# A change to a kernel

A Trainium2 kernel in raw Bass. Each change is traced through the code before it is run; then its result is given, and at the end why.

## The inputs

From the reference program:

~~~python
kernel_name = 'mk_seq_preln_d2_jaxref_r8_a792a7'
~~~

The reference program's inputs, by name, type and shape:

~~~text
L0_attn_x: float32 [16, 256, 128]
L0_attn_time_decay: float32 [128]
L0_attn_time_first: float32 [128]
L0_attn_time_shift: float32 [1, 1, 128]
L0_attn_Wk: float32 [128, 128]
L0_attn_Wv: float32 [128, 128]
L0_attn_Wr: float32 [128, 128]
L0_attn_Wck: float32 [512, 128]
L0_attn_Wcv: float32 [128, 512]
L0_attn_Wcr: float32 [128, 128]
L0_attn_ln1_w: float32 [128]
L0_attn_ln1_b: float32 [128]
L0_attn_ln2_w: float32 [128]
L0_attn_ln2_b: float32 [128]
L0_ffn_w1_w: float32 [512, 128]
L0_ffn_w1_s: float32 [512]
L0_ffn_w2_w: float32 [512, 128]
L0_ffn_w2_s: float32 [512]
L0_ffn_h1_w: float32 [512, 512]
L0_ffn_h1_s: float32 [512]
L0_ffn_h2_w: float32 [512, 512]
L0_ffn_h2_s: float32 [512]
L0_ffn_w3_w: float32 [128, 512]
L0_ffn_w3_s: float32 [128]
L1_attn_Wq: float32 [128, 1024]
L1_attn_Wk: float32 [128, 1024]
L1_attn_Wv: float32 [128, 1024]
L1_attn_Wo: float32 [1024, 128]
L1_attn_bo: float32 [128]
L1_ffn_Wqkv: float32 [6, 128, 3072]
L1_ffn_q_scale: float32 [6, 64]
L1_ffn_k_scale: float32 [6, 64]
L1_ffn_Wo: float32 [6, 1024, 128]
L1_ffn_ln_g: float32 [6, 128]
L1_ffn_ln_b: float32 [6, 128]
L1_ffn_W1: float32 [6, 128, 682]
L1_ffn_b1: float32 [6, 682]
L1_ffn_W2: float32 [6, 341, 128]
L1_ffn_b2: float32 [6, 128]
~~~

## The kernel

This version passes the check below. Parts that the changes do not touch are left out, as marked.

~~~python
import concourse.bass as bass
from concourse import mybir
from contextlib import ExitStack
F32 = mybir.dt.float32
F32R = mybir.dt.float32r
BF16 = mybir.dt.bfloat16
ACT = mybir.ActivationFunctionType
ALU = mybir.AluOpType
AXX = mybir.AxisListType.X
P = 128
C = 128
SEQS, T = 16, 256
NT = SEQS * T // P
TPS = T // P
H, DH = 16, 64
PAIRS = H // 2
INNER = H * DH
HID = 512
HB = HID // P
LAYERS = 6
WIN = 32
NW = T // WIN
WPT = P // WIN
FF = int(C * 4 * 2 / 3)
FBLK = [min(P, FF - c * P) for c in range(-(-FF // P))]
EPS = 1e-5
MASKED = -1.0e30
EXP_SET = "natural_log_exp_and_others"
class Chain:
    def __init__(self, eng, sem, per_step, step):
        self.eng, self.sem, self.base, self.per_step, self.n = eng, sem, step * per_step, per_step, 0
    def __call__(self, ins):
        self.n += 1
        ins.then_inc(self.sem, 1)
        self.eng.wait_ge(self.sem, self.base + self.n)
    def end(self):
        assert self.n == self.per_step, (self.n, self.per_step)
LOADS_A, LOADS_B, LOADS_C, LOADS_CONST, CONSTS = 3, 4, 5, 6, 6
PHASES = 4
def build(nc, dram, out):
    ctx = ExitStack()
    with ctx:
        def sb(name, shape, dt=F32):
            return ctx.enter_context(nc.sbuf_tensor(name, shape, dt))
        def sem(name):
            return ctx.enter_context(nc.semaphore(name))
        psum = ctx.enter_context(nc.psum_tensor("bank", [P, 8, 512], F32))
        bank = [psum[:, i, :] for i in range(8)]
# ... lines 49 to 60 left out
        wqk_stage = sb("wqk_stage", [P, 2 * INNER])
        wqk_split = sb("wqk_split", [P, 2, 2, 2 * INNER], F32R)
        x_split = sb("x_split", [P, 2, T], F32R)
        w1 = sb("w1", [P, 2 * FF])
        w2 = sb("w2", [P, len(FBLK), C])
# ... lines 66 to 68 left out
        ARENA = 29920
        arena = sb("arena", [P, ARENA])
        class Local:
            def __init__(self):
                self.at = 0
            def __call__(self, *shape):
                n = 1
                for s in shape:
                    n *= s
                v = arena[:, self.at:self.at + n]
                self.at += n
                assert self.at <= ARENA, self.at
                names = " ".join("abcd"[i] for i in range(len(shape)))
                if len(shape) > 1:
                    v = v.rearrange(f"p ({names}) -> p {names}", **{"abcd"[i]: s for i, s in enumerate(shape)})
                return v
# ... lines 85 to 100 left out
        def end_phase(eng, k):
            eng.drain().then_inc(phase_end, 1)
            eng.wait_ge(phase_end, 4 * k)
# ... lines 104 to 111 left out
        def rsqrt_step(link, v, y, w):
            link(nc.vector.tensor_tensor(w, y, y, ALU.mult))
            link(nc.vector.scalar_tensor_tensor(w, w, -0.5, v, ALU.mult, ALU.mult))
            link(nc.vector.scalar_tensor_tensor(y, w, 1.5, y, ALU.add, ALU.mult))
        LANES, UT = 2, 4
        UN = UT * P
        SA = NT // (UT * LANES)
        la = Local()
        la.at = weights.at
        def lanes(*shape):
            return [la(*shape) for _ in range(LANES)]
# ... lines 123 to 134 left out
        def flat(v):
            return v.rearrange("p a b -> p (a b)")
        def seqs(v):
            return v.rearrange("p (s t) -> p s t", s=2)
# ... lines 139 to 148 left out
        def phase_a_vector_start(dve):
            dve.wait_ge(loaded_a, LOADS_A * 16)
            for i in range(LANES):
                nc.vector.tensor_copy(a_h[i][:, :, 0], cols_a[:, 0:1].to_broadcast([P, 2])).then_inc(a_fixed, 1)
                nc.vector.memset(a_m[i][:, :, 0], 0.0).then_inc(a_fixed, 1)
                nc.vector.memset(a_bs[i][:, :, 0], 1.0).then_inc(a_fixed, 1)
                nc.vector.memset(a_aa[i][:, :, 0], 0.0).then_inc(a_fixed, 1)
                nc.vector.memset(a_w[i], 0.0).then_inc(a_x_done, 1)
            dve.wait_ge(a_fixed, 4 * LANES)
            dve.wait_ge(a_x_done, LANES)
# ... lines 159 to 161 left out
            def tiles(i, t):
                return x_all[:, bass.ds((LANES * step + i) * UT + t, 1), :].rearrange("p a c -> p (a c)")
            def stats(src, i):
                for t in range(UT):
                    ins = nc.vector.bn_stats(a_st[i][:, t, :], src(t))
                link(ins)
                nc.vector.memset(a_w[i], 0.0)
                for t in range(UT):
                    ins = nc.vector.bn_aggr(a_mv[i][:, t, :], a_st[i][:, t, :])
                link(ins)
            def normalise(dst, src, i):
                rsqrt_step(link, a_var[i], a_y[i], a_w[i])
                for t in range(UT):
                    last = nc.vector.tensor_scalar(dst[:, t, :], src(t), a_mv[i][:, t, 0:1], a_y[i][:, t:t + 1],
                                                   ALU.subtract, ALU.mult)
                return last
# ... lines 178 to 250 left out
        A_LINKS = 32
# ... lines 252 to 254 left out
            def rstd(i):
                link(nc.scalar.activation(a_y[i], a_var[i], ACT.Ln))
                return nc.scalar.activation(a_y[i], a_y[i], ACT.Exp, scale=-0.5)
# ... lines 258 to 306 left out
        def phase_a_gpsimd_steps(pool, step):
            n = LANES * step + 1
            link = Chain(pool, a_pool_chain, 2 * LANES, step)
            for i in range(LANES):
                pool.wait_ge(a_er_plus, n + i)
                pool.wait_ge(a_e, n + i)
                link(nc.gpsimd.tensor_tensor(a_g[i], a_e1[i], a_e2[i], ALU.add))
                link(nc.gpsimd.tensor_tensor(a_er[i], a_er[i], a_g[i], ALU.mult))
                nc.gpsimd.tensor_tensor(a_e2[i], a_e2[i], a_v[i], ALU.mult).then_inc(a_den, 1)
            link.end()
        def phase_a_tensor_steps(pe, step):
            n = LANES * step + 1
            def transposes(dst, src):
                for t in range(UT):
                    last = nc.tensor.transpose(dst[:, t * P:(t + 1) * P], src(t), ident[:, :])
                return last
# ... lines 323 to 327 left out
            for i in range(LANES):
                pe.wait_ge(a_xxx_ready, n + i)
                for j, dst in enumerate((bK, bV, bT0)):
                    last = nc.tensor.matmul(dst[i][:, :], wa[:, j * C:(j + 1) * C], flat(a_xxx[i]), start=True, stop=True)
                last.then_inc(a_kvr, 1)
            for i in range(LANES):
# ... lines 334 to 338 left out
            for i in range(LANES):
                pe.wait_ge(a_xxx2, n + i)
                nc.tensor.matmul(bT0[i][:, :], wa[:, 3 * C:4 * C], flat(a_xxx[i]), start=True, stop=True).then_inc(a_cr, 1)
            for c in range(HB):
                for i in range(LANES):
                    if c >= 2:
                        pe.wait_ge(a_rk_ready, HB * LANES * step + (c - 2) * LANES + i + 1)
                    dst = (bV, bT1)[c % 2][i]
                    nc.tensor.matmul(dst[:, :], wa[:, (4 + c) * C:(5 + c) * C], flat(a_xxx[i]), start=True, stop=True)\
                        .then_inc(a_ck, 1)
            for c in range(HB):
# ... lines 350 to 357 left out
        SB_ = NT // UT
# ... lines 359 to 371 left out
        def scale_b(layer, c):
            return cols_b[:, layer * HB + c:layer * HB + c + 1]
        def normalise_b(u):
            for t in range(UT):
                last = nc.vector.tensor_scalar(
                    b_xn[:, t, :], x_all[:, bass.ds(u * UT + t, 1), :].rearrange("p a c -> p (a c)"),
                    b_mv[:, bass.ds(u * UT + t, 1), 0], b_y[:, bass.ds(u * UT + t, 1)], ALU.subtract, ALU.mult)
            last.then_inc(b_xn_ready, 1)
# ... lines 380 to 431 left out
        def phase_b_tensor(pe):
            def transpose_tokens():
                for t in range(UT):
                    last = nc.tensor.transpose(bank[6][:, t * P:(t + 1) * P], b_xn[:, t, :], ident[:, :])
                last.then_inc(b_xtp, 1)
# ... lines 437 to 439 left out
            with pe.Fori(0, SB_) as u:
                pe.wait_ge(b_xt_ready, u + 1)
                for c in range(HB):
                    if c >= 2:
                        pe.wait_ge(b_h_ready, HB * u + c - 1)
                    nc.tensor.matmul(bank[c % 2][:, :], wb1[:, c * P:(c + 1) * P], b_xt, start=True, stop=True)
                    nc.tensor.matmul(bank[2 + c % 2][:, :], wb1[:, HID + c * P:HID + (c + 1) * P], b_xt,
                                     start=True, stop=True).then_inc(b_up, 1)
                for layer in range(2):
                    if layer == 0:
# ... lines 450 to 471 left out
        TURNS = PAIRS
        LAST_C = SEQS * TURNS
# ... lines 474 to 490 left out
        QSCALE = float(DH) ** -0.5
        TURNED = ((wqt_c, c_wq, QSCALE), (wkt_c, c_wk, 1.0), (wvt_c, c_wv, 1.0))
        UNITS = 14
        V_TURNS = {2: 0, 3: 1, 4: 2, 5: 3}
        OUT_TURN, XT_TURN = 1, 6
        def head_products(pe, left, right, ready, done, base, first_bank=5):
            for g in range(4):
                if g >= 2:
                    pe.wait_ge(done, base + g - 1)
                d = g % 2 * DH
                for j in range(4):
                    a = 4 * (g // 2) + j
                    last = nc.tensor.matmul(bank[first_bank + g % 2][:, j * P:(j + 1) * P], left[d:d + DH, a, :],
                                            right[d:d + DH, a, :], start=True, stop=True)
                last.then_inc(ready, 1)
        def unit(n, left, t, second):
            index = 0
            for u in range(t + 1):
                if left > 0 and (u < t or second):
                    index += 1
                if u < t and has_second(n, left, u):
                    index += 1
            if isinstance(n, int) and n == 0:
                return index
            return n * UNITS - 1 - (1 if left == 0 else 0) + index
        def has_second(n, left, t):
            if t == OUT_TURN:
                return not (isinstance(n, int) and n == 0)
            return left > 0 and t in V_TURNS or left > 1 and t == XT_TURN
        def score_bank(g, hd):
            return bank[2 * (g % 2) + hd]
        def prob_bank(hd):
            return bank[4 + hd]
        def wait_past(eng, s, count):
            if not (isinstance(count, int) and count < 1):
                eng.wait_ge(s, count)
        def sequences_c(eng, turns):
            for s in range(2):
                turns(s, s, 2)
            with eng.Fori(1, SEQS // 2 - 1) as two:
                for s in range(2):
                    turns(two * 2 + s, s, 2)
            for s in range(2):
                turns(SEQS - 2 + s, s, 1 - s)
        def phase_c_vector(dve):
# ... lines 536 to 546 left out
            def normalise(m):
                tile = (m & (SEQS - 1)) * TPS
                for t in range(TPS):
                    last = nc.vector.tensor_scalar(
                        c_xn[:, t, :], x_all[:, bass.ds(tile + t, 1), :].rearrange("p a c -> p (a c)"),
                        c_mv[:, bass.ds(tile + t, 1), 0], c_y[:, bass.ds(tile + t, 1)], ALU.subtract, ALU.mult)
                last.then_inc(c_xn_ready, 1)
            def maximum(g, r):
                for hd in range(2):
                    dve.wait_ge(c_s, 2 * g + hd + 1)
                    last = nc.vector.tensor_reduce(out=c_nm[:, r, hd, :], in_=score_bank(r, hd)[:, :].rearrange("p (j k) -> p j k", j=TPS),
                                                   op=ALU.max, axis=AXX, negate=True)
                last.then_inc(c_max, 1)
            def probabilities(g, r):
                dve.wait_ge(c_exp, g + 1)
                nc.vector.reciprocal(c_inv[:, r, :, :], c_sum[:, r, :, :]).then_inc(c_recip, 1)
                dve.wait_ge(c_recip, g + 1)
                for hd in range(2):
                    for j in range(TPS):
                        last = nc.vector.tensor_scalar(c_e[:, r, hd, j, :], c_e[:, r, hd, j, :], c_inv[:, r, hd, j:j + 1], None, ALU.mult)
                last.then_inc(c_prob, 1)
            def read_probabilities(g, r):
                dve.wait_ge(c_tp, 2 * g + 2)
                wait_past(dve, c_pv, g - 1)
                nc.vector.tensor_copy(c_pt[:, r, 1, :, :], prob_bank(1)[:, :].rearrange("p (k q) -> p k q", k=TPS)).then_inc(c_pt1, 1)
            def read_v(into, v, source):
                k, half = v // 2, v % 2
                return nc.vector.tensor_copy(into[:, k, half * 512:(half + 1) * 512], source[:, :])
            def residual(n, unit):
                dve.wait_ge(c_unit, unit + 1)
                xs = x_all[:, bass.ds(n * TPS, TPS), :]
                nc.vector.tensor_tensor(xs, xs, bank[7][:, 0:TPS * C].rearrange("p (j c) -> p j c", j=TPS), ALU.add).then_inc(c_free, 1)
# ... lines 579 to 592 left out
            def sequence_turns(n, s, left):
                for t in range(TURNS):
# ... lines 595 to 600 left out
                    if t == OUT_TURN and has_second(n, left, t):
                        residual(n - 1, unit(n, left, t, True))
                    if t in V_TURNS and left > 0:
                        dve.wait_ge(c_unit, unit(n, left, t, True) + 1)
                        read_v(c_v[1 - s], V_TURNS[t], bank[7]).then_inc(c_free, 1)
                    if t == XT_TURN - 3 and left > 1:
                        if isinstance(n, int) and n == 0:
                            dve.wait_ge(c_xtp, 2)
                        else:
                            dve.wait_ge(c_unit, unit(n - 1, 2, XT_TURN, True) + 1)
                        normalise(n + 2)
            sequences_c(dve, sequence_turns)
            residual(SEQS - 1, unit(SEQS - 1, 0, OUT_TURN, True) + 1)
            dve.wait_ge(c_free, unit(SEQS - 1, 0, OUT_TURN, True) + 2)
        def phase_c_scalar(act):
            act.wait_ge(c_fixed, 1)
# ... lines 617 to 619 left out
            def exponentials(g, r):
                act.wait_ge(c_max, g + 1)
                wait_past(act, c_tp, 2 * g - 2)
                for hd in range(2):
                    for j in range(TPS):
                        last = nc.scalar.activation(c_e[:, r, hd, j, :], score_bank(r, hd)[:, j * T:(j + 1) * T], ACT.Exp,
                                                    bias=c_nm[:, r, hd, j:j + 1], accum_out=c_sum[:, r, hd, j:j + 1])
                last.then_inc(c_exp, 1)
            def read_probabilities(g, r):
                act.wait_ge(c_tp, 2 * g + 1)
                wait_past(act, c_pv, g - 1)
                nc.scalar.activation(c_pt[:, r, 0, :, :], prob_bank(0)[:, :].rearrange("p (k q) -> p k q", k=TPS), ACT.Copy)\
                    .then_inc(c_pt0, 1)
            def read_outputs(g, into, a):
                act.wait_ge(c_pv, g + 1)
                nc.scalar.activation(into[:, a, :], bank[6][:, 0:T], ACT.Copy).then_inc(c_o_ready, 1)
            def read_qk(into, a, source):
                return nc.scalar.activation(into[:, a, :, :], source[:, :].rearrange("p (m t) -> p m t", m=2), ACT.Copy)
# ... lines 638 to 649 left out
            def sequence_turns(n, s, left):
                for t in range(TURNS):
# ... lines 652 to 662 left out
                    if t == XT_TURN and left > 1:
                        act.wait_ge(c_unit, unit(n, left, t, True) + 1)
                        nc.scalar.activation(c_xt[:, s, :], bank[7][:, 0:T], ACT.Copy).then_inc(c_free, 1)
            sequences_c(act, sequence_turns)
            read_outputs(LAST_C - 1, c_ot[1], TURNS - 1)
        def phase_c_tensor(pe):
# ... lines 669 to 674 left out
            def transpose_tokens(m, into):
                pe.wait_ge(c_xn_ready, m + 1)
                for t in range(TPS):
                    last = nc.tensor.transpose(into[:, t * P:(t + 1) * P], c_xn[:, t, :], ident[:, :])
                return last
            def queries_keys(into, par, a):
                for m, w in enumerate((c_wq, c_wk)):
                    last = nc.tensor.matmul(into[:, m * T:(m + 1) * T], w[:, a * P:(a + 1) * P], c_xt[:, par, :], start=True, stop=True)
                return last
            def values(into, par, v):
                k, half = v // 2, v % 2
                return nc.tensor.matmul(into[:, :], c_xt[:, par, k * P:(k + 1) * P], c_wv[:, half * 512:(half + 1) * 512],
                                        start=True, stop=True)
            def scores(g, r, par, a):
                wait_past(pe, c_exp, g - 1)
                for j in range(TPS):
                    for hd in range(2):
                        rows = slice(hd * DH, (hd + 1) * DH)
                        last = nc.tensor.matmul(score_bank(r, hd)[:, j * T:(j + 1) * T], c_qk[par][rows, a, 0, j * P:(j + 1) * P],
                                                c_qk[par][rows, a, 1, :], start=True, stop=True)
                        if j == TPS - 1:
                            last.then_inc(c_s, 1)
            def turn_probabilities(g, r):
                pe.wait_ge(c_prob, g + 1)
                for hd in range(2):
                    wait_past(pe, (c_pt0, c_pt1)[hd], g)
                    for k in range(TPS):
                        for j in range(TPS):
                            last = nc.tensor.transpose(prob_bank(hd)[:, k * T + j * P:k * T + (j + 1) * P],
                                                       c_e[:, r, hd, j, k * P:(k + 1) * P], ident[:, :])
                    last.then_inc(c_tp, 1)
            def attend(g, r, par, a):
                pe.wait_ge(c_pt0, g + 1)
                pe.wait_ge(c_pt1, g + 1)
                wait_past(pe, c_o_ready, g)
                for k in range(TPS):
                    for hd in range(2):
                        h = 2 * a + hd
                        last = nc.tensor.matmul(bank[6][hd * DH:(hd + 1) * DH, 0:T], c_v[par][:, k, h * DH:(h + 1) * DH],
                                                c_pt[:, r, hd, k, :], start=(k == 0), stop=(k == TPS - 1), skip_group_check=True,
                                                tile_position=(0, hd * DH))
                last.then_inc(c_pv, 1)
            def output(n, par):
                pe.wait_ge(c_o_ready, TURNS * (n + 1))
                for j in range(TPS):
                    for a in range(PAIRS):
                        nc.tensor.matmul(bank[7][:, j * C:(j + 1) * C], c_ot[par][:, a, j * P:(j + 1) * P], wo_c[:, a, :],
                                         start=(a == 0), stop=False)
                    last = nc.tensor.matmul(bank[7][:, j * C:(j + 1) * C], ones_row[:, :], bo[:, :], start=False, stop=True)
                return last
            for m in range(2):
# ... lines 726 to 744 left out
            def sequence_turns(n, s, left):
                for t in range(TURNS):
# ... lines 747 to 762 left out
                    if has_second(n, left, t):
                        pe.wait_ge(c_free, unit(n, left, t, True))
                        if t == OUT_TURN:
                            output(n - 1, 1 - s).then_inc(c_unit, 1)
# ... lines 767 to 770 left out
            sequences_c(pe, sequence_turns)
            pe.wait_ge(c_free, unit(SEQS - 1, 0, OUT_TURN, True) + 1)
            output(SEQS - 1, 1).then_inc(c_unit, 1)
        ld = Local()
        LAST = LAYERS * SEQS - 1
        QUADS = H // 4
        d_xs = ld(TPS, C)
        d_xt = [ld(T) for _ in range(2)]
        d_raw = [ld(2 * H, DH) for _ in range(TPS)]
        d_rot = [ld(2 * H, DH) for _ in range(TPS)]
        d_sq, d_t2 = ld(2 * H, DH), ld(2 * H, DH)
# ... lines 782 to 798 left out
        NF = len(FBLK)
# ... lines 800 to 808 left out
        LOADS_FF = 5
        back = [sem(f"d_back{g}") for g in range(4)]
        KEEP = NT // len(back)
        x_kept = Local()(NT, C)
        ZEROS = 6
        def at_least(eng, s, count):
            if not (isinstance(count, int) and count < 1):
                eng.wait_ge(s, count)
        def slot_of(n, s):
            return SLOTS0 + SLOTS * n + s
        def read(eng, n, s):
            eng.wait_ge(s_tev, slot_of(n, s) + 1)
        PT, X2, XT, QK = (0, 3), 2, 5, (6, 10)
        def x2_slot(n):
            return 0 if n > LAST else X2
        def slot_xt(f):
            return slot_of(f - 2, XT) if not (isinstance(f, int) and f == 0) else 0
        def slot_bank(s):
            return bank[4 + s % 2]
        def layer_of(f):
            return f >> 4
        def sequence(n):
            return n & (SEQS - 1)
        def before_first(n):
            return (LAST - n) // LAST
        def front_tokens(dve, f):
            at_least(dve, s_tp, slot_xt(f - 1) + 1 if not (isinstance(f, int) and f == 0) else 0)
            if f >= 2:
                dve.wait_ge(s_x_done, f - 1)
            nc.vector.tensor_copy(d_xs, x_all[:, bass.ds(sequence(f) * TPS, TPS), :]).then_inc(s_xs, 1)
        def front_split(dve, f, link):
            if isinstance(f, int) and f == 0:
                dve.wait_ge(s_tev, 1)
            else:
                read(dve, f - 2, XT)
            at_least(dve, s_proj, 8 * f)
            link(nc.vector.tensor_copy(x_split[:, 0, :], d_xt[f % 2]))
            nc.vector.tensor_tensor(x_split[:, 1, :], d_xt[f % 2], x_split[:, 0, :].bitcast(F32), ALU.subtract)\
                .then_inc(s_split, 1)
        def front_sums(dve, f, j, halves=(0, 1)):
            dve.wait_ge(s_sq, TPS * f + j + 1)
            for m in halves:
                last = nc.vector.tensor_reduce(out=d_ss[:, m * H:(m + 1) * H], in_=d_sq[:, m * H:(m + 1) * H, :], op=ALU.add, axis=AXX)
            if 1 in halves:
                last.then_inc(s_ss, 1)
        def front_norm(dve, f, j, link):
            dve.wait_ge(s_y, TPS * f + j + 1)
            link(nc.vector.scalar_tensor_tensor(d_w, d_ss, 1e-24, d_w, ALU.max, ALU.mult))
            link(nc.vector.scalar_tensor_tensor(d_y, d_w, 3.0, d_y, ALU.subtract, ALU.mult))
            nc.vector.tensor_tensor(d_raw[j], d_raw[j], d_y.unsqueeze(2).to_broadcast([P, 2 * H, DH]), ALU.mult)\
                .then_inc(s_norm, 1)
        def front_cos(dve, f, j, halves=(0, 1)):
            par = layer_of(f) & 1
            dve.wait_ge(s_norm, TPS * f + j + 1)
            dve.wait_ge(s_tab, layer_of(f) + 1)
            if not (isinstance(f, int) and f == 0):
                dve.wait_ge(s_tp, slot_of(f - 2, QK[j]) + 4)
            for m in halves:
                tab = rope_d[:, bass.ds(par, 1), j, m, :].to_broadcast([P, H, DH])
                nc.vector.tensor_tensor(d_rot[j][:, m * H:(m + 1) * H, :], d_raw[j][:, m * H:(m + 1) * H, :], tab, ALU.mult)\
                    .then_inc(s_t1, 1)
        def softmax_max(dve, n, j, link):
            both = psum[:, 2:4, :]
            dve.wait_ge(s_s, 2 * (TPS * n + j) + 2)
            link(nc.vector.tensor_reduce(out=d_mx, in_=both.rearrange("p b (h k) -> p (b h) k", h=8), op=ALU.max, axis=AXX))
            if not (isinstance(n, int) and n == 0):
                dve.wait_ge(s_tp, slot_of(n - 1, PT[j]) + 2)
            nc.vector.tensor_tensor(d_e[j].rearrange("p s h k -> p h s k"),
                                    both.rearrange("p b (h s k) -> p (b h) s k", h=8, s=2),
                                    d_mx.unsqueeze(2).unsqueeze(3).to_broadcast([P, H, 2, WIN]), ALU.subtract)\
                .then_inc(s_sub, 1)
        def softmax_prob(dve, n, j, link):
            dve.wait_ge(s_exp, TPS * n + j + 1)
            link(nc.vector.tensor_reduce(out=d_sum, in_=d_e[j].rearrange("p s h k -> p h s k"), op=ALU.add, axis=mybir.AxisListType.XY))
            link(nc.vector.reciprocal(d_inv, d_sum))
            nc.vector.tensor_tensor(d_e[j], d_e[j], d_inv.unsqueeze(1).unsqueeze(3).to_broadcast([P, 2, H, WIN]), ALU.mult).then_inc(s_prob, 1)
        def split_weights(dve, layer_next, link):
            par = layer_next & 1
            dve.wait_ge(loaded_qk, 16 * (layer_next + 1))
            hi = wqk_split[:, bass.ds(par, 1), 0, :].rearrange("p a n -> p (a n)")
            lo = wqk_split[:, bass.ds(par, 1), 1, :].rearrange("p a n -> p (a n)")
            link(nc.vector.tensor_copy(hi, wqk_stage[:, :]))
            nc.vector.tensor_tensor(lo, wqk_stage[:, :], hi.bitcast(F32), ALU.subtract).then_inc(s_wsplit, 1)
        def residual(dve, n, j):
            dve.wait_ge(s_acc, TPS * n + j + 2)
            dve.wait_ge(s_tp, slot_of(n, X2) + 1)
            xs = x_all[:, bass.ds(sequence(n) * TPS + j, 1), :].rearrange("p a c -> p (a c)")
            nc.vector.tensor_tensor(d_x2[:, j, :], xs, bank[j][:, 0:C], ALU.add)
            nc.vector.tensor_tensor(xs, xs, bank[j][:, 0:C], ALU.add).then_inc(s_x2, 1)
        def ffn_norm(dve, n, link, weights_loaded):
            dve.wait_ge(s_y2, n + 1)
            link(nc.vector.scalar_tensor_tensor(d_wf, bank[3][:, 0:T], EPS, d_wf, ALU.add, ALU.mult))
            link(nc.vector.scalar_tensor_tensor(d_r, d_wf, 3.0, d_r, ALU.subtract, ALU.mult))
            dve.wait_ge(loaded_ff, weights_loaded)
            link(nc.vector.scalar_tensor_tensor(d_xc, bank[2][:, 0:T], cols_d[:, 0:1], d_r, ALU.mult, ALU.mult))
            nc.vector.tensor_scalar(d_xn, d_xc, -0.5, cols_d[:, 1:2], ALU.mult, ALU.add).then_inc(s_xn, 1)
        def ffn_gate(dve, n, c):
            m = FBLK[c]
            dve.wait_ge(s_gl, NF * n + c + 1)
            nc.vector.scalar_tensor_tensor(d_h[0:m, c, :], bank[2 + c % 2][0:m, T:2 * T], cols_d[0:m, 2 + c:3 + c],
                                           d_gl[0:m, c % 2, :], ALU.add, ALU.mult).then_inc(s_h, 1)
        def ffn_residual(dve, n, tile):
            dve.wait_ge(s_ffo, n + 1)
            dve.wait_ge(s_x2, TPS * n + 2)
            xs = x_all[:, bass.ds(tile, TPS), :]
            nc.vector.tensor_tensor(xs, xs, bank[6][:, 0:T].rearrange("p (t c) -> p t c", t=TPS), ALU.add).then_inc(s_x_done, 1)
        def ffn_tile(n):
            return (sequence(n + SEQS - 1) + before_first(n)) * TPS
        def ffn_loaded(n):
            return ((n + SEQS - 1) >> 4) * (16 * LOADS_FF) + 1
        D_LINKS = 14
        QK_SCALE = 8.0 / 4.0
# ... lines 921 to 996 left out
        def add_kept(dve):
            for g in range(NT // KEEP):
                dve.wait_ge(back[g], 16)
                s = slice(g * KEEP, (g + 1) * KEEP)
                nc.vector.tensor_tensor(x_all[:, s, :], x_all[:, s, :], x_kept[:, s, :], ALU.add).then_inc(s_x_done, 1)
        def phase_d_scalar(act):
            def front_xt(f, s):
                act.wait_ge(s_tp, slot_xt(f) + 1)
                at_least(act, s_split, f - 1)
                at_least(act, s_u, NW * (f - 1))
                src = slot_bank(s)
                nc.scalar.activation(d_xt[f % 2][0:C // 2, :], src[0:C // 2, 0:T], ACT.Copy)
                nc.scalar.activation(d_xt[f % 2][C // 2:C, 1:], src[C // 2:C, 0:T - 1], ACT.Copy).then_inc(s_tev, 1)
            def front_raw(f, j, chunks):
                i = TPS * f + j
                for c in chunks:
                    act.wait_ge(s_proj, 4 * i + c + 1)
                    if c == 0:
                        at_least(act, s_rope, i - 1)
                    nc.scalar.activation(d_raw[j][:, 8 * c:8 * c + 8, :], bank[c % 2][:, :].rearrange("p (h d) -> p h d", h=8),
                                         ACT.Copy).then_inc(s_raw, 1)
            def front_sq(f, j):
                i = TPS * f + j
                act.wait_ge(s_raw, 4 * i + 4)
                at_least(act, s_ss, i)
                nc.scalar.activation(d_sq, d_raw[j], ACT.Square).then_inc(s_sq, 1)
            def front_rsqrt(f, j):
                i = TPS * f + j
                act.wait_ge(s_ss, i + 1)
                nc.scalar.activation(d_y, d_ss, ACT.Ln, bias=1e-24).then_inc(d_act_chain, 1)
                act.wait_ge(d_act_chain, 2 * i + 1)
                nc.scalar.activation(d_y, d_y, ACT.Exp, scale=-0.5).then_inc(d_act_chain, 1)
                act.wait_ge(d_act_chain, 2 * i + 2)
                nc.scalar.activation(d_w, d_y, ACT.Square).then_inc(s_y, 1)
            def front_queries(f, j):
                at_least(act, s_s, 2 * TPS * f)
                for q in range(2):
                    act.wait_ge(s_tp, slot_of(f - 1, QK[j] + q) + 1)
                    nc.scalar.activation(d_q[:, 4 * q:4 * q + 4, j * P:(j + 1) * P],
                                         slot_bank(QK[j] + q)[:, :].rearrange("p (a t) -> p a t", a=4), ACT.Copy).then_inc(s_tev, 1)
            def front_keys(f, j):
                at_least(act, s_s, 2 * TPS * f)
                at = WIN + j * P
                for q in range(2):
                    act.wait_ge(s_tp, slot_of(f - 1, QK[j] + 2 + q) + 1)
                    src = slot_bank(QK[j] + 2 + q)[:, :].rearrange("p (a t) -> p a t", a=4)
                    nc.scalar.activation(d_k[0:DH, 4 * q:4 * q + 4, 0, at:at + P], src[0:DH], ACT.Copy)
                    nc.scalar.activation(d_k[DH:P, 4 * q:4 * q + 4, 1, at:at + P], src[DH:P], ACT.Copy).then_inc(s_tev, 1)
            def softmax_exp(n, j):
                act.wait_ge(s_sub, TPS * n + j + 2)
                nc.scalar.activation(d_e[j], d_e[j], ACT.Exp, scale=QK_SCALE).then_inc(s_exp, 1)
            def probabilities(n, j):
                for q in range(2):
                    act.wait_ge(s_tp, slot_of(n, PT[j] + q) + 1)
                    act.wait_ge(s_acc, TPS * n + j + 1)
                    nc.scalar.activation(d_pt[:, q, :, :], slot_bank(PT[j] + q)[:, :].rearrange("p (a q) -> p a q", a=QUADS),
                                         ACT.Copy).then_inc(s_tev, 1)
            def token_products(n, windows):
                act.wait_ge(s_acc, TPS * n + 1)
                for w in windows:
                    act.wait_ge(s_u, NW * n + w + 1)
                    nc.scalar.activation(d_u[:, 1 + w, :, :], bank[6 + w % 2][:, :].rearrange("p (a c) -> p a c", a=QUADS),
                                         ACT.Copy).then_inc(s_uev, 1)
            def ffn_tokens(n):
                act.wait_ge(s_tp, slot_of(n, x2_slot(n)) + 1)
                src = slot_bank(X2)
                nc.scalar.activation(d_xf[0:C // 2, :], src[0:C // 2, 0:T], ACT.Copy)
                nc.scalar.activation(d_xf[C // 2:C, 1:], src[C // 2:C, 0:T - 1], ACT.Copy).then_inc(s_tev, 1)
            def ffn_square(n):
                act.wait_ge(s_mean, n + 1)
                nc.scalar.activation(d_v, bank[2][:, 0:T], ACT.Square).then_inc(s_xsq, 1)
            def ffn_rsqrt(n):
                act.wait_ge(s_varp, n + 1)
                nc.scalar.activation(d_r, bank[3][:, 0:T], ACT.Ln, bias=EPS).then_inc(s_ln, 1)
                act.wait_ge(s_ln, 2 * n + 1)
                nc.scalar.activation(d_r, d_r, ACT.Exp, scale=-0.5).then_inc(s_ln, 1)
                act.wait_ge(s_ln, 2 * n + 2)
                nc.scalar.activation(d_wf, d_r, ACT.Square).then_inc(s_y2, 1)
            def ffn_gelu(n, c):
                m = FBLK[c]
                act.wait_ge(s_up, NF * n + c + 1)
                if c >= 2:
                    act.wait_ge(s_h, NF * n + c - 1)
                nc.scalar.activation(d_gl[0:m, c % 2, :], bank[2 + c % 2][0:m, 0:T], ACT.Gelu,
                                     bias=cols_d[0:m, 2 + NF + c:3 + NF + c]).then_inc(s_gl, 1)
# ... lines 1082 to 1134 left out
                    softmax_exp(n + 1, 0)
                    front_keys(n + 1, 1)
                    front_rsqrt(n + 2, 0)
                    front_raw(n + 2, 1, range(2))
                    front_raw(n + 2, 1, range(2, 4))
                    front_sq(n + 2, 1)
            ffn_tokens(LAST + 1)
            ffn_square(LAST + 1)
            ffn_rsqrt(LAST + 1)
            nc.scalar.preload_act_table(ACT.Gelu)
            for c in range(NF):
                ffn_gelu(LAST + 1, c)
        def phase_d_gpsimd(pool):
            def tables(layer_next):
                par = layer_next & 1
                pool.wait_ge(loaded_sc, 16 * (layer_next + 1))
                half = DH // 2
                for m in range(2):
                    sc = qk_scale[:, m * DH:(m + 1) * DH]
                    nc.gpsimd.tensor_tensor(rope_d[:, bass.ds(par, 1), :, m, :].rearrange("p a t d -> p (a t) d"),
                                            rope[:, :, m, :], sc.unsqueeze(1).to_broadcast([P, TPS, DH]), ALU.mult)
                    for a, z in ((0, half), (half, 0)):
                        last = nc.gpsimd.tensor_tensor(
                            rope_d[:, bass.ds(par, 1), :, 2 + m, a:a + half].rearrange("p a t d -> p (a t) d"),
                            rope[:, :, 2 + m, a:a + half], sc[:, z:z + half].unsqueeze(1).to_broadcast([P, TPS, half]), ALU.mult)
                last.then_inc(s_tab, 1)
            def rotate(f, j):
                i = TPS * f + j
                par = layer_of(f) & 1
                half = DH // 2
                pool.wait_ge(s_tab, layer_of(f) + 1)
                at_least(pool, s_rope, i)
                pool.wait_ge(s_norm, i + 1)
                for m in range(2):
                    for a, z in ((0, half), (half, 0)):
                        last = nc.gpsimd.tensor_tensor(
                            d_t2[:, m * H:(m + 1) * H, a:a + half], d_raw[j][:, m * H:(m + 1) * H, z:z + half],
                            rope_d[:, bass.ds(par, 1), j, 2 + m, a:a + half].to_broadcast([P, H, half]), ALU.mult)
                last.then_inc(d_pool_chain, 1)
                pool.wait_ge(d_pool_chain, i + 1)
                pool.wait_ge(s_t1, 2 * i + 2)
                nc.gpsimd.tensor_tensor(d_rot[j], d_rot[j], d_t2, ALU.add).then_inc(s_rope, 1)
            pool.wait_ge(d_zero, ZEROS)
            tables(0)
            for j in range(TPS):
                rotate(0, j)
            rotate(1, 0)
            for layer in range(LAYERS):
                tables(layer + 1)
                for b in range(SEQS):
                    n = layer * SEQS + b
                    rotate(n + 1, 1)
                    rotate(n + 2, 0)
        def phase_d_tensor(pe):
            def slot_free(n, s):
                if not (isinstance(n, int) and SLOTS0 + SLOTS * n + s < 3):
                    read(pe, n - 1 if s < 2 else n, (s - 2) % SLOTS)
            def front_xt(f, s):
                pe.wait_ge(s_xs, f + 1)
                if s:
                    slot_free(f - 2, XT)
                for t in range(TPS):
                    last = nc.tensor.transpose(slot_bank(s)[:, t * P:(t + 1) * P], d_xs[:, t, :], ident[:, :])
                last.then_inc(s_tp, 1)
            def front_project(f, j, chunks=range(4)):
                i = TPS * f + j
                par = layer_of(f) & 1
                pe.wait_ge(s_split, f + 1)
                pe.wait_ge(s_wsplit, layer_of(f) + 1)
                for c in chunks:
                    at_least(pe, s_raw, 4 * i + c - 1)
                    if j == 0 and c < 2 and f >= 2:
                        pe.wait_ge(s_x2, TPS * f + c - 1)
                    for q, (xp, wp) in enumerate(((0, 0), (1, 0), (0, 1))):
                        w = wqk_split[:, bass.ds(par, 1), wp, c * 512:(c + 1) * 512].rearrange("p a n -> p (a n)")
                        last = nc.tensor.matmul(bank[c % 2][:, :], x_split[:, xp, j * P:(j + 1) * P], w,
                                                start=(q == 0), stop=(q == 2))
                    last.then_inc(s_proj, 1)
            def front_transpose(f, j):
                pe.wait_ge(s_rope, TPS * f + j + 1)
                for q in range(4):
                    slot_free(f - 1, QK[j] + q)
                    for a in range(4):
                        h = 2 * (4 * q + a)
                        last = nc.tensor.transpose(slot_bank(QK[j] + q)[:, a * P:(a + 1) * P],
                                                   d_rot[j][:, h:h + 2, :].rearrange("p h d -> p (h d)"), ident[:, :])
                    last.then_inc(s_tp, 1)
            def scores(n, j):
                pe.wait_ge(s_sub, TPS * n + j + 1)
                at_least(pe, s_h, NF * n)
                read(pe, n - 1, QK[j] + 1)
                read(pe, n - 1, QK[j] + 3)
                for b in range(2):
                    nc.tensor.matmul(bank[2 + b][:, :], ident_bf[:, :], mask_bf[:, j, :, :].rearrange("p h k -> p (h k)"),
                                     start=True, stop=True)
                    for a in range(4):
                        for w in range(WPT):
                            at = j * P + w * WIN
                            last = nc.tensor.matmul(bank[2 + b][w * WIN:(w + 1) * WIN, a * P:(a + 1) * P],
                                                    d_q[:, 4 * b + a, at:at + WIN], d_k[:, 4 * b + a, :, at:at + 2 * WIN],
                                                    start=False, stop=True, skip_group_check=True, tile_position=(0, w * WIN))
                    last.then_inc(s_s, 1)
            def probabilities(n, j):
                pe.wait_ge(s_prob, TPS * n + j + 1)
                for q in range(2):
                    slot_free(n, PT[j] + q)
                    for a in range(QUADS):
                        last = nc.tensor.transpose(slot_bank(PT[j] + q)[:, a * P:(a + 1) * P],
                                                   d_e[j][:, q, 4 * a:4 * a + 4, :].rearrange("p h k -> p (h k)"), ident[:, :])
                    last.then_inc(s_tp, 1)
            def token_products(n, windows):
                pe.wait_ge(s_split, n + 1)
                for w in windows:
                    pe.wait_ge(s_uev, NW * n + w + 1)
                    if w == 0:
                        pe.wait_ge(s_x_done, n + 1)
                    for q in range(4):
                        last = nc.tensor.matmul(bank[6 + w % 2][q * WIN:(q + 1) * WIN, :], d_xt[n % 2][:, w * WIN:(w + 1) * WIN],
                                                m_vo[:, 4 * q:4 * q + 4, :].rearrange("p a c -> p (a c)"), start=True, stop=True,
                                                tile_position=(0, q * WIN))
                    last.then_inc(s_u, 1)
            def attention(n, j):
                pe.wait_ge(s_uev, NW * n + WPT * (j + 1) + 2)
                read(pe, n, PT[j] + 1)
                pe.wait_ge(s_raw, 8 * n + 15 + j)
                for q in range(2):
                    for a in range(QUADS):
                        for w in range(WPT):
                            last = nc.tensor.matmul(bank[j][w * WIN:(w + 1) * WIN, 0:C], d_pt[:, q, a, w * WIN:(w + 1) * WIN],
                                                    d_u[:, WPT * j + w + q, a, :], start=(q == 0 and a == 0),
                                                    stop=(q == 1 and a == QUADS - 1), skip_group_check=True,
                                                    tile_position=(0, w * WIN))
                last.then_inc(s_acc, 1)
            def ffn_tokens(n):
                pe.wait_ge(s_x2, TPS * n + 2)
                slot_free(n, x2_slot(n))
                for t in range(TPS):
                    last = nc.tensor.transpose(slot_bank(X2)[:, t * P:(t + 1) * P], d_x2[:, t, :], ident[:, :])
                last.then_inc(s_tp, 1)
            def ffn_mean(n):
                pe.wait_ge(s_sub, TPS * n + 3 if n <= LAST else TPS * n + 2)
                read(pe, n, x2_slot(n))
                nc.tensor.matmul(bank[2][:, 0:T], centre_mat[:, :], d_xf, start=True, stop=True).then_inc(s_mean, 1)
            def ffn_var(n):
                pe.wait_ge(s_xsq, n + 1)
                nc.tensor.matmul(bank[3][:, 0:T], mean_mat[:, :], d_v, start=True, stop=True).then_inc(s_varp, 1)
            def ffn_up(n, c):
                m = FBLK[c]
                if c == 0:
                    pe.wait_ge(s_xn, n + 1)
                else:
                    at_least(pe, s_h, NF * n + c - 1 if c >= 2 else 0)
                for half, first in ((0, FF), (1, 0)):
                    last = nc.tensor.matmul(bank[2 + c % 2][0:m, half * T:(half + 1) * T],
                                            w1[:, first + c * P:first + c * P + m], d_xn, start=True, stop=True)
                last.then_inc(s_up, 1)
            def ffn_down(n):
                pe.wait_ge(s_h, NF * n + NF)
                for t in range(TPS):
                    for c, m in enumerate(FBLK):
                        nc.tensor.matmul(bank[6][:, t * C:(t + 1) * C], d_h[0:m, c, t * P:(t + 1) * P], w2[0:m, c, :],
                                         start=(c == 0), stop=False)
                    last = nc.tensor.matmul(bank[6][:, t * C:(t + 1) * C], ones_row[:, :], b2[:, :], start=False, stop=True)
                last.then_inc(s_ffo, 1)
            pe.wait_ge(d_zero, ZEROS)
            pe.wait_ge(loaded_ff, 16 * LOADS_FF + 1)
            front_xt(0, 0)
            for j in range(TPS):
                front_project(0, j)
            front_xt(1, XT)
            front_transpose(0, 0)
            front_project(1, 0, range(2))
            front_project(1, 0, range(2, 4))
            scores(0, 0)
            front_transpose(0, 1)
            front_project(1, 1)
            scores(0, 1)
            for layer in range(LAYERS):
                pe.wait_ge(loaded_vo, 32 * (layer + 1))
                pe.wait_ge(s_x_done, SEQS * layer + 1)
                head_products(pe, wvt, wo, s_m, s_m_ready, 4 * layer, 6)
                for b in range(SEQS):
                    n = layer * SEQS + b
                    pe.wait_ge(s_m_ready, 4 * layer + 4)
                    probabilities(n, 0)
                    token_products(n, range(0, 2))
                    token_products(n, range(2, 4))
                    token_products(n, range(4, 6))
                    ffn_tokens(n)
                    attention(n, 0)
                    token_products(n, range(6, 8))
                    ffn_mean(n)
                    probabilities(n, 1)
                    front_xt(n + 2, XT)
                    ffn_var(n)
                    attention(n, 1)
                    front_transpose(n + 1, 0)
                    pe.wait_ge(loaded_ff, ffn_loaded(n))
                    ffn_up(n, 0)
                    ffn_up(n, 1)
                    front_project(n + 2, 0, range(2))
                    ffn_up(n, 2)
                    front_project(n + 2, 0, range(2, 4))
                    scores(n + 1, 0)
                    front_transpose(n + 1, 1)
                    ffn_down(n)
                    front_project(n + 2, 1, range(2))
                    scores(n + 1, 1)
                    front_project(n + 2, 1, range(2, 4))
            ffn_tokens(LAST + 1)
            ffn_mean(LAST + 1)
            ffn_var(LAST + 1)
            pe.wait_ge(loaded_ff, 16 * LOADS_FF * LAYERS + 1)
            for c in range(NF):
                ffn_up(LAST + 1, c)
            ffn_down(LAST + 1)
        def weights_of(name, layer):
            return dram[name][bass.ds(layer % LAYERS, 1)].rearrange("a p n -> (a p) n")
        def load_qk(sp, layer):
            at_least(sp, s_wsplit, layer)
            sp.dma_start(wqk_stage[:, :], weights_of("wqk", layer)).then_inc(loaded_qk, 16)
            at_least(sp, s_tab, layer)
            sp.dma_start(qk_scale[:, :], weights_of("qk_scale", layer).to_broadcast([P, 2 * DH])).then_inc(loaded_sc, 16)
        def load_vo(sp, layer):
            at_least(sp, s_m, 4 * layer)
            sp.dma_start(wvt[:, :, :], weights_of("wvt", layer).rearrange("(a p) c -> p a c", p=P)).then_inc(loaded_vo, 16)
            sp.dma_start(wo[:, :, :], weights_of("wo", layer).rearrange("(a p) c -> p a c", p=P)).then_inc(loaded_vo, 16)
        def load_ff(sp, layer):
            if layer > 0:
                sp.wait_ge(s_ffo, SEQS * layer + 1)
            sp.dma_start(w1[:, :], weights_of("w1", layer)).then_inc(loaded_ff, 16)
            full = FF // P
            sp.dma_start(w2[:, 0:full, :], weights_of("w2", layer)[0:full * P, :].rearrange("(b p) c -> p b c", p=P))\
                .then_inc(loaded_ff, 16)
            sp.dma_start(w2[0:FBLK[-1], full, :], weights_of("w2", layer)[full * P:FF, :]).then_inc(loaded_ff, 16)
            sp.dma_start(cols_d[:, :], weights_of("cols_d", layer)).then_inc(loaded_ff, 16)
            sp.dma_start(b2[:, :], weights_of("b2", layer)).then_inc(loaded_ff, 16)
        block = ctx.enter_context(nc.Block())
        @block.sync
        def _(sp):
            sp.dma_start(x_all[:, 0:NT, :], dram["x"].rearrange("n p c -> p n c")).then_inc(loaded_x, 16)
            sp.dma_start(cols_a, dram["cols_a"]).then_inc(loaded_a, 16)
            sp.dma_start(ident[:, :], dram["ident"]).then_inc(loaded_const, 16)
            sp.dma_start(wa, dram["wa"]).then_inc(loaded_a, 16)
            sp.dma_start(wcv, dram["wcv"].rearrange("(b p) c -> p b c", p=P)).then_inc(loaded_a, 16)
            sp.dma_start(mask_stage, dram["mask"].rearrange("t p k -> p t k")).then_inc(loaded_const, 16)
            for k in range(4):
                sp.dma_start(rope[:, :, k, :], dram["rope"][k].rearrange("(t p) d -> p t d", p=P)).then_inc(loaded_const, 16)
            sp.dma_start(cols_b, dram["cols_b"]).then_inc(loaded_b, 16)
            sp.dma_start(wb1, dram["wb1"]).then_inc(loaded_b, 16)
            sp.dma_start(wbh, dram["wbh"].rearrange("l (b p) n -> p l b n", p=P)).then_inc(loaded_b, 16)
            sp.dma_start(wb3, dram["wb3"].rearrange("(b p) c -> p b c", p=P)).then_inc(loaded_b, 16)
            sp.dma_start(wqt_c, dram["wqt_c"].rearrange("(a p) c -> p a c", p=P)).then_inc(loaded_c, 16)
            sp.dma_start(wkt_c, dram["wkt_c"].rearrange("(a p) c -> p a c", p=P)).then_inc(loaded_c, 16)
            sp.dma_start(wvt_c, dram["wvt_c"].rearrange("(a p) c -> p a c", p=P)).then_inc(loaded_c, 16)
            sp.dma_start(wo_c, dram["wo_c"].rearrange("(a p) c -> p a c", p=P)).then_inc(loaded_c, 16)
            sp.dma_start(bo[:, :], dram["bo"]).then_inc(loaded_c, 16)
            sp.wait_ge(const_ready, CONSTS)
            load_qk(sp, 0)
            load_vo(sp, 0)
            load_ff(sp, 0)
            sp.wait_ge(phase_end, 4 * 3)
            for g in range(NT // KEEP):
                s = slice(g * KEEP, (g + 1) * KEEP)
                sp.dma_start(out[s].rearrange("n p c -> p n c"), x_all[:, s, :]).then_inc(kept, 16)
            load_qk(sp, 1)
            for layer in range(LAYERS):
                load_vo(sp, layer + 1)
                load_qk(sp, layer + 2)
                load_ff(sp, layer + 1)
            sp.wait_ge(loaded_x, 16)
            sp.wait_ge(loaded_qk, 16 * (LAYERS + 2))
            sp.wait_ge(loaded_sc, 16 * (LAYERS + 2))
            sp.wait_ge(loaded_vo, 32 * (LAYERS + 1))
            sp.wait_ge(loaded_ff, 16 * LOADS_FF * (LAYERS + 1) + 1)
            sp.wait_ge(phase_end, 4 * PHASES)
            sp.wait_ge(kept, 16 * (NT // KEEP))
            for g in range(NT // KEEP):
                s = slice(g * KEEP, (g + 1) * KEEP)
                sp.dma_start(x_kept[:, s, :], out[s].rearrange("n p c -> p n c")).then_inc(back[g], 16)
            for g in range(NT // KEEP):
                s = slice(g * KEEP, (g + 1) * KEEP)
                sp.wait_ge(s_x_done, LAST + 4 + g)
                sp.dma_start(out[s].rearrange("n p c -> p n c"), x_all[:, s, :]).then_inc(stored, 16)
            sp.wait_ge(stored, 16 * (NT // KEEP))
            sp.wait_ge(loaded_a, LOADS_A * 16)
            sp.wait_ge(loaded_b, LOADS_B * 16)
            sp.wait_ge(loaded_c, LOADS_C * 16)
        @block.vector
        def _(dve):
            dve.wait_ge(loaded_const, LOADS_CONST * 16)
            nc.vector.tensor_copy(ident_bf[:, :], ident[:, :]).then_inc(const_ready, 1)
            for t in range(TPS):
                nc.vector.tensor_copy(mask_bf[:, t, :, :], mask_stage[:, t, :].unsqueeze(1).to_broadcast([P, 8, 2 * WIN]))\
                    .then_inc(const_ready, 1)
            nc.vector.memset(ones_row[:, :], 1.0).then_inc(const_ready, 1)
            nc.vector.memset(mean_mat[:, :], 1.0 / C).then_inc(const_ready, 1)
            dve.wait_ge(const_ready, CONSTS - 1)
            nc.vector.tensor_tensor(centre_mat[:, :], ident[:, :], mean_mat[:, :], ALU.subtract).then_inc(const_ready, 1)
            dve.wait_ge(loaded_x, 16)
            phase_a_vector_start(dve)
            with dve.Fori(0, SA) as step:
                phase_a_vector_steps(dve, step)
            end_phase(dve, 1)
            nc.vector.memset(b_w[:, :NT // 2], 0.0).then_inc(b_x_done, 1)
            nc.vector.memset(b_w[:, NT // 2:], 0.0).then_inc(b_down, 1)
            phase_b_vector(dve)
            end_phase(dve, 2)
            phase_c_vector(dve)
            end_phase(dve, 3)
            phase_d_vector(dve)
            end_phase(dve, 4)
            add_kept(dve)
        @block.scalar
        def _(act):
            nc.scalar.preload_act_table_set(EXP_SET)
            act.wait_ge(const_ready, CONSTS)
            act.wait_ge(loaded_a, LOADS_A * 16)
            with act.Fori(0, SA) as step:
                phase_a_scalar_steps(act, step)
            end_phase(act, 1)
            phase_b_scalar(act)
            end_phase(act, 2)
            nc.scalar.preload_act_table_set(EXP_SET)
            phase_c_scalar(act)
            end_phase(act, 3)
            nc.scalar.preload_act_table_set(EXP_SET)
            phase_d_scalar(act)
            end_phase(act, 4)
        @block.gpsimd
        def _(pool):
            with pool.Fori(0, SA) as step:
                phase_a_gpsimd_steps(pool, step)
            end_phase(pool, 1)
            end_phase(pool, 2)
            end_phase(pool, 3)
            phase_d_gpsimd(pool)
            end_phase(pool, 4)
# ... lines 1473 to 1501 left out
def window_masks():
    import numpy as np
    out = np.zeros((TPS, P, 2 * WIN), np.float32)
    r, k = np.arange(P) % WIN, np.arange(2 * WIN)
    banned = (k[None, :] - WIN > r[:, None]) | (r[:, None] > k[None, :])
    out[:] = np.where(banned, np.float32(MASKED), np.float32(0.0))
    out[0, :WIN, :WIN] = np.float32(MASKED)
    return out
# ... lines 1510 to 1513 left out
    def block_cols(v):
        n = -(-v.shape[-1] // P)
        z = np.zeros(v.shape[:-1] + (n * P,), f)
        z[..., : v.shape[-1]] = v
        return np.swapaxes(z.reshape(v.shape[:-1] + (n, P)), -1, -2)
# ... lines 1519 to 1548 left out
def kernel(**inputs):
    import concourse.bacc as bacc
    from concourse.bass_utils import run_bass_kernel_spmd
    nc = bacc.Bacc("TRN2", target_bir_lowering=False, num_devices=1)
    arrays, dram = {}, {}
    for name, a in laid_out(inputs).items():
        arrays[f"in_{name}"] = a
        dram[name] = nc.dram_tensor(f"in_{name}", a.shape, mybir.dt.from_np(a.dtype), kind="ExternalInput").ap()
    out = nc.dram_tensor("out_x", (NT, P, C), F32, kind="ExternalOutput").ap()
    build(nc, dram, out)
    r = run_bass_kernel_spmd(nc, [arrays], core_ids=[0])
    return r.results[0]["out_x"].reshape(SEQS, T, C)
~~~

## The check

Each version is built for the chip and then run in the instruction-level simulator with its race detector on. The run must end, and the outputs must be finite and agree with the reference within bounds. A version can fail by a data race, a semaphore race, a deadlock, NaN or inf, wrong values, a read of memory that it has not written, or a refusal by the build. The simulator fills memory that was never written with NaN and refuses most reads of bytes that still belong to an earlier tile.

## Change 1, to the kernel above

~~~diff
--- before.py
+++ after.py
@@ -1297,6 +1297,9 @@
                     last = nc.tensor.matmul(bank[6][:, t * C:(t + 1) * C], ones_row[:, :], b2[:, :], start=False, stop=True)
                 last.then_inc(s_ffo, 1)
             pe.wait_ge(d_zero, ZEROS)
+            t_sel = d_raw[0].rearrange("p h d -> p (h d)")
+            t_r = x_split
+            nc.tensor.matmul(bank[7][:, 0:T], wqk_split[32:64, 0, 0, 0:128], x_split[32:64, 0, :], start=True, stop=True)
             pe.wait_ge(loaded_ff, 16 * LOADS_FF + 1)
             front_xt(0, 0)
             for j in range(TPS):
~~~

### Trace

1. The diff has one hunk, in `phase_d_tensor`, after `pe.wait_ge(d_zero, ZEROS)` and before the `loaded_ff` wait. `t_sel` and `t_r` are Python views that no instruction uses. The added instruction is one TensorE matmul: stationary `wqk_split[32:64, 0, 0, 0:128]`, moving `x_split[32:64, 0, :]`, output `bank[7][:, 0:T]`, start and stop set. It adds no wait and no increment.

2. Operand shapes. The stationary is 32 partitions by 128 columns and the moving is 32 partitions by 256 columns. The output is 128 partitions by 256 fp32, which is 1 KiB of one 2 KiB bank. Both inputs are F32R in SBUF and start at partition 32, a legal row tile by the Trainium skill's TensorE page on packing small matmuls. `t_sel` rearranges `[P, 2 * H, DH]`, a plain merge. Nothing here gives the build cause to refuse.

3. Does bank 7 hold live data? Its last printed phase C reader is `residual(SEQS - 1, ...)` on VectorE, and `phase_c_vector` then waits on `c_free` before `end_phase(dve, 3)`. TensorE's phase D presumably follows its own end-of-phase barrier; its block is in left-out lines. Later use of bank 7 comes from `head_products(..., 6)` and `token_products`, both with `start=True` on the same TensorE queue, and the PSUM page says matmuls complete in program order. `slot_bank` reaches only banks 4 and 5. The result is never read, so finite garbage there would reach no output.

4. Who writes `x_split`? The printed writer is `front_split`: `link(nc.vector.tensor_copy(x_split[:, 0, :], d_xt[f % 2]))` and the subtraction into `x_split[:, 1, :]`. It is an allocation of its own, `x_split = sb("x_split", [P, 2, T], F32R)`, so arena traffic from phases A to C does not land in it.

5. Can `front_split` for f = 0 precede the new matmul? It begins with `dve.wait_ge(s_tev, 1)`. The first `s_tev` increment comes from ScalarE's `front_xt(0, 0)`, which waits `s_tp, slot_xt(0) + 1` = 1. The first `s_tp` increment comes from TensorE's `front_xt(0, 0)`, which the code issues after the new matmul. The chain is therefore new matmul, transposes, `s_tp` = 1, `d_xt[0]` copy, `s_tev` = 1, `x_split` write. On every schedule the matmul reads partitions 32 to 63 of `x_split[:, 0, :]` before that write.

6. Could an earlier write cover those bytes? `d_zero` reaches `ZEROS = 6` through left-out lines, so its targets cannot be listed. The passing code gives no need to clear `x_split`, since `front_split` writes both halves completely before `front_project` reads them behind `pe.wait_ge(s_split, f + 1)`. No printed line of phases A to C names it. The forecast rests on the printed writer alone.

7. Middle and last trips: for f >= 1, `x_split` is rewritten behind `at_least(dve, s_proj, 8 * f)`, and the added matmul runs only once, before all of them. The f = 0 overwrite is ordered behind the new read by the chain of step 5, so this buffer carries no race but only a read of bytes nobody has filled.

8. Who writes `wqk_split`? `split_weights(dve, 0, link)` does, after `dve.wait_ge(loaded_qk, 16)`, and signals `s_wsplit`. The normal reader waits `pe.wait_ge(s_wsplit, layer_of(f) + 1)`; the new matmul does not. The call for layer 0 sits in left-out `phase_d_vector`. If it follows the zeroing there, nothing orders that write against this read, which is either a data race or a second unwritten read. If it precedes the last `d_zero` increment on VectorE, part of it may be ordered. This fault is thus possible, while step 5 is certain on the printed lines.

9. Other waits: `loaded_ff` follows the new matmul unchanged, and no semaphore count moves, so neither a hang nor a semaphore race arises.

10. Weighing: the moving operand is read before its only printed write on every schedule, and the simulator fills such memory with NaN. The product lands in bank 7 and is overwritten unread, so the expected report is the unwritten read itself rather than NaN in an output. The unordered access to `wqk_split` ranks second, as it depends on unseen placement. The forecast is a failure by a read of memory never written.

Verdict before the run: it reads memory that it has not written, or goes out of bounds (chance of passing: 4 in 100).

### Result

The version read memory that it had not written, or went out of bounds.

~~~text
RuntimeError: Attempt to read data for sbuf tensor wqk_split (id: 19) accessed memory that's uninitialized
~~~

## Trying a fix

Step 8 has this fault: `wqk_split (id: 19)` is the stationary operand. Step 5 has the same slip for `x_split`. A repair can wait for both `s_split` and `s_wsplit` counts before the matmul, with its place ahead of `front_project(0, j)`, whose `s_proj` increments release the next `x_split` write.

~~~diff
--- before.py
+++ after.py
@@ -1300,7 +1300,9 @@
             t_sel = d_raw[0].rearrange("p h d -> p (h d)")
             t_r = x_split
-            nc.tensor.matmul(bank[7][:, 0:T], wqk_split[32:64, 0, 0, 0:128], x_split[32:64, 0, :], start=True, stop=True)
             pe.wait_ge(loaded_ff, 16 * LOADS_FF + 1)
             front_xt(0, 0)
+            pe.wait_ge(s_split, 1)
+            pe.wait_ge(s_wsplit, 1)
+            nc.tensor.matmul(bank[7][:, 0:T], wqk_split[32:64, 0, 0, 0:128], x_split[32:64, 0, :], start=True, stop=True)
             for j in range(TPS):
                 front_project(0, j)
~~~

Both waits repeat what `front_project(0, 0)` requires next, so they add no new dependency and both operands are written. The next `x_split` write waits for `s_proj` at 8, reached only by later matmuls on the same queue. Bank 7 is next used by `head_products`, after `s_raw` waits that follow this matmul. The remaining risk is a left-out use of bank 7 or a complaint about the 32-row F32R tile. Chance of passing: 90 in 100.

The patched version passed the check.

The pass confirms that both operands are written before the moved matmul reads them and that its place brings no race; the patched version was not run on a chip. The patch cures the fault. It gives up the early place before the `loaded_ff` wait: the matmul now follows both splits. A place between `front_project(0, 0)` and `front_project(0, 1)` would also serve. The two waits were not tested apart.

## Why change 1 failed

The rule is the check's own: a plain matmul's read of memory never written is refused, even where the product goes unread. Before the change, the printed TensorE readers of the split buffers stood in `front_project`, behind its waits on `s_split` and `s_wsplit`.

On a chip the code points to no harm (not run): the product in `bank[7]` is not read before `head_products` overwrites it with `start=True`.

The trace in hindsight. The forecast was right. It was decided in step 5, on `x_split`, while the run reported the operand that step 8 had offered as "a second unwritten read".

Step 10 is false in "The unordered access to `wqk_split` ranks second": that read is the one reported. The result settles step 8's doubt for this run, and leaves the `x_split` read unreported, though the chain of step 5 holds in the code.

Steps 3, 6 and 8 rested partly on left-out lines: TensorE's phase barrier, the targets of `d_zero`, and the place of `split_weights` for layer 0. The patched version has neither unwritten read, since its matmul waits for both splits.

To carry over. When an added instruction reads a buffer, check each operand, in a matmul the stationary and the moving one, for its first writer and for the wait its normal reader uses, even if the result is never read.
